# A change to a kernel

A Trainium2 kernel in raw Bass. Each change is traced through the code before it is run; then its result is given, and at the end why.

## The inputs

From the reference program:

~~~python
kernel_name = 'mk_vit_tower_postln_d1_tok_img768_r4_d5e3ba'
~~~

The reference program's inputs, by name, type and shape:

~~~text
x: float32 [64, 3, 96, 96]
L0_tok_W: float32 [192, 768]
L0_tok_b: float32 [192]
L0_attn_w_qkv: float32 [192, 576]
L0_attn_w_proj: float32 [192, 192]
L0_attn_b_proj: float32 [192]
L0_attn_temperature: float32 [12, 1, 1]
L0_ffn_input_ids: int32 [1, 512]
L0_ffn_gate_w: float32 [192, 8]
L0_ffn_gate_bias: float32 [8]
L0_ffn_w1: float32 [8, 192, 768]
L0_ffn_w2: float32 [8, 768, 192]
L0_ffn_w3: float32 [8, 192, 768]
L0_ffn_w1s: float32 [192, 768]
L0_ffn_w2s: float32 [768, 192]
L0_ffn_w3s: float32 [192, 768]
~~~

## The kernel

This version passes the check below. Parts that the changes do not touch are left out, as marked.

~~~python
from contextlib import ExitStack
import numpy as np
import concourse.bass as bass
from concourse import mybir
ALU = mybir.AluOpType
ACT = mybir.ActivationFunctionType
AX = mybir.AxisListType
F32 = mybir.dt.float32
F16 = mybir.dt.float16
I32 = mybir.dt.int32
IMAGES, CHAN, SIDE, PATCH = 64, 3, 96, 16
GRID = SIDE // PATCH
# ... lines 13 to 15 left out
C = 192
# ... lines 17 to 23 left out
G = 8
GT = G * N
GROUPS = IMAGES // G
TM = 96
GTILES = GT // TM
E, I = 8, 768
IC = I // 128
# ... lines 31 to 42 left out
UPW = 2 * I
DNW = IC * C
STW = 2 * UPW + DNW
TAIL, MAIN, DOWN = 0, UPW, 2 * UPW
MAIN_LO, DOWN_LO = STW, STW + UPW
WF = STW + UPW + DNW
# ... lines 49 to 51 left out
SILU_S, CLIP_HI, CLIP_LO, H_S, Y_S = range(5)
NSC = 5
ROUTE_G = 20
ROUTE_GS = 9
# ... lines 56 to 72 left out
CON, CON_W = _columns([
    ("ident", 128), ("before", XT), ("eye", N), ("qmask", HH), ("omask", HH), ("rank8", E),
    ("rowid", SHT), ("padid", 1), ("steps", SHT), ("tileno", RTILES), ("upto", E * E), ("below", E * E)])
def build_program(nc, xT, params, consts, w_all, out, xbuf, dbuf, rbuf):
    ctx = ExitStack()
    def sb(name, shape, dt=F32):
        return ctx.enter_context(nc.sbuf_tensor(name, shape, dt))
    def sem(name):
        return ctx.enter_context(nc.semaphore(name))
    with ctx:
        W16 = sb("W16", [128, (E + 1) * WF], F16)
        stage = sb("stage", [128, STW])
        mains = stage[:, MAIN:STW], W16[:, E * WF:(E + 1) * WF].bitcast(F32)[:, 0:UPW + DNW]
        par = sb("par", [128, PAR_W])
        con = sb("con", [128, CON_W])
        wsq = sb("wsq", [128, 2])
        wstat = sb("wstat", [128, 4])
        wscale = sb("wscale", [128, 1])
        rscale = sb("rscale", [128, E + 1])
        shc = sb("shc", [128, NSC])
        tile_w = sb("tile_w", [1, RTILES], I32)
        sct = sb("sct", [128, NSC, RTILES])
        ones = sb("ones", [128, 128])
# ... lines 96 to 101 stand in the diff
        before16 = sb("before16", [128, XT], F16)
        both = sb("both", [128, SHT * E], F16)
        pos = sb("pos", [XT, 2, SHT], I32)
        wgt = sb("wgt", [XT, 2, SHT])
        slot_raw = sb("slot", [XT, RTILES * 2])
        slot_ys = sb("slot_ys", [XT, RTILES])
        fnm = sb("fnm", [128, SHT])
        fstats = sb("fstats", [128, SHT, 6])
        fmv = sb("fmv", [128, SHT, 2])
        fve = sb("fve", [128, SHT])
        frs = sb("frs", [128, SHT])
        A_SIZES = [("xin", (128, KI, GT)), ("hT", (HC, 2, G, 64)), ("qblk", (RT, 2, G, ROWS)), ("kT", (RT, 2, 2, GT)),
                   ("vv", (128, 4, C)), ("h0b", (HC, 2, GT)), ("S0", (ROWS, 16, 64)), ("S1", (ROWS, 16, 64)),
                   ("PT0", (128, 2, TRIPLES * ROWS)), ("PT1", (128, 2, TRIPLES * ROWS)), ("oT", (RT, 2, GT)),
                   ("tmask", (ROWS, 2, 2, N)), ("h1T", (HC, GTILES, 2, TM)), ("smax", (ROWS, 2, 16)),
                   ("ssum", (ROWS, 2, 16)), ("h1g", (TM, GTILES, C)), ("stats", (TM, GTILES, 6)),
                   ("mv", (TM, GTILES, 2)), ("veps", (TM, GTILES)), ("rstd", (TM, GTILES)), ("ntemp", (ROWS, TRIPLES))]
# ... lines 119 to 122 left out
        arena = sb("arena", [128, max(arena_w + HW, H_FROM + SHT * (HW + C))])
# ... lines 124 to 165 left out
        x16 = view(W16[:, E * WF + 2 * (UPW + DNW):(E + 1) * WF], (EARLY, HX))
        x32 = view(arena[:, f_at["hhT1"]:f_at["hhT1"] + EARLY * C], (EARLY, C))
        slot = view(slot_raw[:, :], (RTILES, 2))
        assert WF == SHT * C * 2
        fin = view(W16[:, WF:2 * WF].bitcast(F32), (SHT, C))
# ... lines 171 to 177 left out
        bank = [ctx.enter_context(nc.psum_tensor(f"bank{i}", [128, 512], F32)) for i in range(8)]
        wtotal = bank[5][:, 500:501]
        logits = bank[4][0:TM, 440:440 + GTILES * E]
        logits_last = bank[5][0:TM, 400:400 + GTILES * E]
        wtotal_last = bank[7][:, 500:501]
# ... lines 183 to 234 left out
        s_ext = sem("heads_partly_read")
        s_wmain = [sem(f"weights_main_in{i}") for i in range(2)]
        s_wtail = sem("weights_tail_in")
        s_wm = sem("weights_row_squares")
        s_wM = sem("weights_squares")
        s_wst = sem("weights_scale_steps")
        s_ws = sem("weights_scale")
        s_whi = sem("weights_hi")
        s_wlo = sem("weights_lo")
# ... lines 244 to 249 stand in the diff
        s_rin = sem("choices_in")
        s_route = sem("routing_chain")
        s_both = sem("both_choices")
        s_cnt = sem("counts_done")
        s_pos = sem("positions_ready")
        s_h1in = [sem(f"h1_in{q}") for q in range(3)]
        s_wgt = sem("choice_weights")
        s_mark = sem("second_choice_marked")
        s_scat = [sem(f"rows_dispatched{m}") for m in range(FLIGHT)]
        s_xl = [sem(f"x_in{i}") for i in range(2)]
# ... lines 260 to 271 left out
        s_hlo = sem("h_lo")
# ... lines 273 to 288 left out
        def wait_apart(eng, signal, count):
            count = count if isinstance(count, int) else eng.compute_val(count)
            eng.wait_ge(s_par, 32)
            eng.wait_ge(signal, count)
# ... lines 293 to 323 left out
        ZPART = RTILES // (GROUPS - 2)
# ... lines 325 to 334 left out
        def _(sp):
            def load_group(g):
                sp.dma_start(xin, xT[:, :, bass.ds(g * GT, GT)].rearrange("c p n -> p c n")).then_inc(s_xin, 16)
            def load_main(e, odd):
                sp.dma_start(mains[odd], w_all[bass.ds(e, 1), :, MAIN:STW]
                             .rearrange("o p n -> p (o n)")).then_inc(s_wmain[odd], 16)
            def load_tail(e):
                sp.dma_start(stage[:, TAIL:MAIN], w_all[bass.ds(e, 1), :, TAIL:MAIN]
                             .rearrange("o p n -> p (o n)")).then_inc(s_wtail, 16)
            def zero_rows(tile, tiles):
                sp.dma_start(dbuf[bass.ds(tile * XT, tiles * XT), :].rearrange("(t p) n -> p t n", p=128),
# ... lines 346 to 349 left out
            def store_group(g):
                sp.wait_ge(s_h1, g * GTILES + GTILES)
                sp.dma_start(xbuf[bass.ds(g * GT, GT), :].rearrange("(t p) n -> p t n", p=TM),
                             h1g).then_inc(s_h1o, 16)
            def store_choice(g):
                sp.wait_ge(s_rc, g + 1)
                sp.dma_start(rbuf[bass.ds(g * GT, GT), :].rearrange("(t p) n -> p t n", p=TM),
                             rout[:, :, :, :].rearrange("p t w e -> p t (w e)")).then_inc(s_rco, 16)
# ... lines 358 to 367 left out
            zero_rows(ZPART * (GROUPS - 2), RTILES - ZPART * (GROUPS - 2))
            zero_spare()
            def group(g, odd, load=True, choice=True, store=True, main=True):
# ... lines 371 to 375 left out
                if main:
                    wait_apart(sp, s_wlo, g * 2 + 2)
                    load_main(g + 2, odd)
                if choice:
# ... lines 380 to 383 left out
            group(0, 0, choice=False)
# ... lines 385 to 388 left out
            sp.wait_ge(s_tok, 2 * GROUPS)
            sp.wait_ge(s_h1o, 16 * (GROUPS - 3))
            sp.dma_start(x32, xbuf[0:EARLY * XT, :].rearrange("(k p) n -> p k n", p=XT)).then_inc(s_x32, 16)
            group(GROUPS - 2, 0, load=False)
# ... lines 393 to 396 left out
            def shared_rows(n):
                if isinstance(n, int):
                    return x16[:, n, :] if n < EARLY else h16[:, n, 0:HX]
                return h16_raw.bitcast(F16)[:, bass.ds(n * DX, HX)]
# ... lines 401 to 410 left out
            def last_choices():
                sp.wait_ge(s_rc, GROUPS)
                at = (GROUPS - 1) * GT
                for t in range(GTILES):
                    done = 0
                    while done < TM:
                        k, p = divmod(at + t * TM + done, XT)
                        n = min(TM - done, XT - p)
                        sp.dma_start(R3[p:p + n, k, :, :].rearrange("p w e -> p (w e)"),
                                     rout[done:done + n, t, :, :].rearrange("p w e -> p (w e)")).then_inc(s_rlast, 16)
# ... lines 421 to 424 left out
            group(GROUPS - 1, 1, load=False, store=False, choice=False, main=False)
# ... lines 426 to 428 left out
            sp.wait_ge(s_h1o, 16 * (GROUPS - 2))
            sp.wait_ge(s_pj, GROUPS * GTILES)
            load_h1(0)
            sp.wait_ge(s_lgr, GROUPS)
            load_h1(1)
            sp.wait_ge(s_h1o, 16 * GROUPS)
# ... lines 435 to 471 left out
        def _(pe):
# ... lines 473 to 508 left out
            def scores(g, h, between=None, routing=False):
# ... lines 510 to 513 left out
                for tp in range(2):
                    for b in range(4):
# ... lines 516 to 525 left out
                        if h == 0 and n == 7:
                            weights_sum(g, wtotal)
# ... lines 528 to 558 left out
            def proj(g):
                pe.wait_ge(s_oT, g * 4 + 4)
                pe.wait_ge(s_h0b, g + 1)
                for t in range(GTILES):
# ... lines 563 to 570 left out
            def router_T(g, b0=2):
                pe.wait_ge(s_h1, g * GTILES + GTILES)
                for t in range(GTILES):
# ... lines 574 to 579 left out
            def router_tile(g, t, o, scores_read):
# ... lines 581 to 587 left out
                if t == GTILES - 1:
                    m.then_inc(s_lg, 1)
            def weights_sum(e, o):
                pe.wait_ge(s_wm, e * 2 + 2)
                for part in range(2):
                    m = pe.matmul(o, ones[:, :], wsq[:, part:part + 1], start=(part == 0), stop=(part == 1),
                                  skip_group_check=True)
                m.then_inc(s_wM, 1)
# ... lines 596 to 607 left out
            def U(i, b, off, parts_n=(0, 1), parts_k=(0, 1)):
                if 0 in parts_k:
                    wait_apart(pe, s_xl[b], x_landed(i, b))
                for n in parts_n:
                    for k in parts_k:
# ... lines 613 to 615 left out
                        parts = ((0, 0, MAIN), (0, 0, MAIN_LO), (1, 0, MAIN), (0, 1, TAIL), (1, 1, TAIL))
                        for z, (lo, tail, at) in enumerate(parts):
                            m = pe.matmul(bank[2 * k + n][:, 0:I // 2], xT16[:, b, lo, tail, :],
                                          W16[:, bass.ds(off + at + col, I // 2)],
                                          start=(z == 0), stop=(z == len(parts) - 1))
                        m.then_inc(s_ud, 1)
            def D(i, b, off):
                pe.wait_ge(s_hT16[b], (i - b) * 8 + 16)
                pe.wait_ge(s_y[b], i - b + 2)
                for ic in range(IC):
                    for z, (lo, at) in enumerate(((0, DOWN), (0, DOWN_LO), (1, DOWN))):
                        m = pe.matmul(bank[6 + b][:, 0:C], hhT[b][:, ic // 3, lo, ic % 3, :], W16[:, bass.ds(off + at + ic * C, C)],
# ... lines 628 to 631 left out
            def expert_of(i):
                return pe.value_load(tile_w[0:1, bass.ds(i - SH1, 1)], min_val=0, max_val=E * WF)
            def step(i, b, prev, cur):
                cur = cur(i)
                U(i, b, cur)
                if not (isinstance(i, int) and i < 2):
                    D(i - 2, b, prev(i - 2))
            pe.wait_ge(s_ones, 1)
            for n in range(WARM):
                pe.matmul(bank[7][:, 0:128], ones[:, :], ones[:, :], start=True, stop=True)
# ... lines 642 to 651 left out
            def group(g, start=False, last=False):
                scores(g, 0, None if last else embed(g + 1, 0))
                if not start:
                    router_T(g - 1)
                scores(g, 1, None if last else embed(g + 1, 1), routing=not start)
                probsT(g, 0)
                if not last:
                    project(g + 1, 0)
                heads(g, 0)
                if not last:
                    project(g + 1, 1)
                probsT(g, 1)
                if not last:
                    values(g + 1, (0,))
                heads(g, 1)
                if not last:
                    values(g + 1, (1,))
                    pe.wait_ge(s_k, g * 4 + 8)
                else:
                    U(0, 0, 0, parts_k=(0,))
                proj(g)
                if last:
                    U(0, 0, 0, parts_k=(1,))
            group(0, start=True)
            with pe.Fori(1, GROUPS - 1) as g:
                group(g)
            group(GROUPS - 1, last=True)
# ... lines 679 to 686 stand in the diff
            pe.wait_ge(s_wlo, 2 * (E + 1))
            for i in (SH1, SH1 + 1):
                step(i, i % 2, shared, expert_of)
            fours_from(pe, SH1 + 2, SH2, lambda i, b: step(i, b, expert_of, expert_of))
            for i in (SH2, SH2 + 1):
                step(i, i % 2, expert_of, shared)
            fours_from(pe, SH2 + 2, ALLT - 1, lambda i, b: step(i, b, shared, shared))
            step(ALLT - 1, (ALLT - 1) % 2, shared, shared)
            for i in (ALLT - 2, ALLT - 1):
                D(i, i % 2, 0)
        @block.scalar
        def _(act):
            AC = nc.scalar
            def hT_out(g, parts=(0, 1)):
                if not first(g) and 0 in parts:
                    act.wait_ge(s_h0b, g)
                for mt in parts:
                    act.wait_ge(s_tok, g * 2 + mt + 1)
                    AC.activation(hT[:, mt, :, 0:N], bank[mt][0:HC, 0:GT].rearrange("p (b n) -> p b n", b=G),
                                  ACT.Identity, bias=P("btok")[0:HC, mt:mt + 1]).then_inc(s_hT, 1)
            def q_out(g):
                for tp in range(2):
                    act.wait_ge(s_qk, g * 4 + 1 + tp)
                    for hh in range(HH):
                        m = AC.activation(qblk[:, tp].rearrange("p b (h n) -> p h b n", h=HH)[:, hh],
# ... lines 712 to 714 left out
            def k_out(g):
                for tp in range(2):
                    act.wait_ge(s_qk, g * 4 + 3 + tp)
                    for j, (lo, hi) in enumerate(((0, 64), (64, RT))):
                        AC.copy(kT[lo:hi, tp, j, :], bank[6 + tp][lo:hi, 0:GT]).then_inc(s_k, 1)
            def v_out(g):
                for half in range(2):
                    act.wait_ge(s_vd, g * 2 + half + 1)
                    AC.copy(vv[:, half * 2:half * 2 + 2, :],
                            bank[half][:, 0:2 * C].rearrange("p (a n) -> p a n", a=2)).then_inc(s_v, 1)
            def exps(g, h):
                act.wait_ge(s_sub, g * 2 + h + 1)
                AC.activation(S[h][:, :, 0:N], S[h][:, :, 0:N], ACT.Exp).then_inc(s_ex, 1)
            def probsT_out(g, h):
                for pair in range(2):
                    act.wait_ge(s_T, g * 4 + h * 2 + pair + 1)
                    AC.copy(PT[h][:, pair, :], bank[2 + pair][:, 0:TRIPLES * ROWS]).then_inc(s_PT, 1)
            def h1T_out(g, b0=2):
                act.wait_ge(s_hTd, g * 2 + 1)
                AC.copy(h1T[:, 0:2, :, :], bank[b0][0:HC, 0:4 * TM]
                        .rearrange("p (t c n) -> p t c n", t=2, c=2)).then_inc(s_h1T, 1)
                act.wait_ge(s_hTd, g * 2 + 2)
                AC.copy(h1T[:, 2, :, :], bank[b0 + 1][0:HC, 0:2 * TM]
                        .rearrange("p (c n) -> p c n", c=2)).then_inc(s_h1T, 1)
            def logits_out(g, src=logits):
# ... lines 740 to 742 left out
                AC.activation(rl[:, 1, :], src, ACT.Abs).then_inc(s_ra, 1)
                AC.copy(rl[:, 0, :], src).then_inc(s_lgr, 1)
                act.wait_ge(s_ra, g * 3 + 1)
                AC.activation(rl[:, 2, :], rl[:, 1, :], ACT.Exp, scale=-1.0).then_inc(s_ra, 1)
            def softplus_ln(g):
                act.wait_ge(s_ra, g * 3 + 2)
                AC.activation(rl[:, 3, :], rl[:, 2, :], ACT.Ln, bias=ones[0:TM, 0:1]).then_inc(s_ra, 1)
            def weights_hi(e, odd, parts=(0, 1)):
                wait_apart(act, s_ws, e + 1)
                for part in parts:
# ... lines 753 to 767 stand in the diff
                AC.activation(x16[:, :, C:2 * C1], x32[:, :, C1:C], ACT.Copy, scale=XS).then_inc(s_x16h, 1)
            def rows_hi(q):
                lo, hi = BATCHES[q]
                act.wait_ge(s_h1in[q], 16)
                AC.activation(h16[:, lo:hi, 0:C], h1[:, lo:hi, :], ACT.Copy, scale=XS)
                AC.activation(h16[:, lo:hi, C:2 * C1], h1[:, lo:hi, C1:C], ACT.Copy, scale=XS).then_inc(s_h16h, 1)
            def group(g, odd, start=False, last=False):
                if not start:
                    h1T_out(g - 1)
                if not last:
                    hT_out(g + 1, (0,))
                exps(g, 0)
                weights_hi(g, odd, (0,))
                if last:
                    early_hi()
                if not last:
# ... lines 784 to 786 left out
                weights_hi(g, odd, (1,))
                exps(g, 1)
                probsT_out(g, 0)
                if not last:
# ... lines 791 to 794 left out
                if not last:
                    k_out(g + 1)
                    v_out(g + 1)
                    weights_squares(g + 1, 1 - odd)
            def scale(i, c):
                if isinstance(i, int) and (i < SH1 or i >= SH2):
                    return shc[:, c:c + 1]
                return sct[:, c, bass.ds(i - SH1, 1)]
            def silu(i, col):
                for n in range(2):
                    if not first(i):
                        act.wait_ge(s_h, i * 2 + n - 1)
                    wait_apart(act, s_ud, n + 1 if first(i) else i * 4 + 2 * n + 1)
                    AC.activation(sg[:, n * (I // 2):(n + 1) * (I // 2)], bank[n][:, 0:I // 2], ACT.Silu,
                                  scale=col).then_inc(s_sg, 1)
            def h_hi(i, b, col):
                for q in range(2):
# ... lines 812 to 814 left out
                    AC.activation(hsp[b][:, q, 0, :], up[:, q * (I // 2):(q + 1) * (I // 2)], ACT.Copy,
                                  scale=col).then_inc(s_hhi, 1)
            def y_out(i, b, reused=True):
# ... lines 818 to 821 left out
                AC.activation(yy[:, b, :], bank[6 + b][:, 0:C], ACT.Copy,
                              scale=slot_ys[:, bass.ds(i - SH1, 1)]).then_inc(s_y[b], 2)
            def final_norm(q):
# ... lines 825 to 827 left out
                for k in range(lo, hi):
                    m = AC.activation(rows[:, k, :], rows[:, k, :], ACT.Identity, scale=frs[:, k:k + 1],
                                      bias=fnm[:, k:k + 1])
                m.then_inc(s_fn, 1)
            def step(i, b, cur):
                silu(i, scale(i, SILU_S) if cur else shc[:, SILU_S:SILU_S + 1])
                h_hi(i, b, scale(i, H_S) if cur else shc[:, H_S:H_S + 1])
# ... lines 835 to 838 left out
            k_out(0)
            v_out(0)
            weights_squares(0, 0)
            group(0, 0, start=True)
            group(1, 1)
            with act.Fori(0, 2) as it:
                group(it * 2 + 2, 0)
                group(it * 2 + 3, 1)
            group(6, 0)
            group(GROUPS - 1, 1, last=True)
# ... lines 849 to 865 stand in the diff
            def shared_out(lo, hi):
                for k in (hi - 2, hi - 1):
                    act.wait_ge(s_y[k % 2], y_done(k))
                AC.dma_start(xbuf[lo * XT:hi * XT, :].rearrange("(k p) n -> p k n", p=XT),
                             acc[:, lo:hi, :]).then_inc(s_ao, 16)
            act.wait_ge(s_pos, 2)
            for i in range(SH1, SH1 + 4):
                step(i, i % 2, True)
                if i == SH1:
                    shared_out(0, SH1 // 2)
# ... lines 876 to 879 left out
            def routed(i, b):
                step(i, b, True)
                y_out(i - 2, b)
            tiles_from(act, SH1 + 4, SH2, routed)
            for i in (SH2, SH2 + 1):
                step(i, i % 2, False)
                y_out(i - 2, i % 2)
            tiles_from(act, SH2 + 2, ALLT - 1, lambda i, b: step(i, b, False))
            step(ALLT - 1, (ALLT - 1) % 2, False)
# ... lines 889 to 891 left out
        def _(dve):
            V = nc.vector
            def mask_max(g, h):
# ... lines 895 to 897 left out
                for tp in range(2):
                    m = V.tensor_tensor(by_bank[:, tp],
                                        bank[4 + 2 * h + tp][0:ROWS, 0:8 * N].rearrange("p (b j m) -> p b j m", b=4, j=2),
                                        tmask[:, :, tp, :].rearrange("p j (o m) -> p o j m", o=1)
                                        .to_broadcast([ROWS, 4, 2, N]), ALU.mult)
# ... lines 903 to 908 left out
            def normalise(g, h):
                dve.wait_ge(s_sr, g * 2 + h + 1)
                p = S[h][:, :, 0:N]
                V.tensor_tensor(p, p, ssum[:, h, :].rearrange("p (s o) -> p s o", o=1).to_broadcast([ROWS, 16, N]),
                                ALU.mult).then_inc(s_pn[h], 1)
            def sums(g, h):
                dve.wait_ge(s_ex, g * 2 + h + 1)
                V.tensor_reduce(ssum[:, h, :], S[h][:, :, 0:N], AX.X, ALU.add).then_inc(s_su, 1)
                dve.wait_ge(s_su, g * 2 + h + 1)
                V.reciprocal(ssum[:, h, :], ssum[:, h, :]).then_inc(s_sr, 1)
            def heads_out(g, h, between=lambda: None):
                for r in range(2):
                    dve.wait_ge(s_O, g * 4 + h * 2 + r + 1)
                for k in range(HH):
                    for r in range(2):
# ... lines 924 to 927 left out
                        if k == 0:
                            V.tensor_scalar(dst, src, msk, None, ALU.mult).then_inc(s_ext, 1)
                        else:
                            dve.wait_ge(s_ext, g * 8 + h * 4 + (k - 1) * 2 + r + 1)
                            V.scalar_tensor_tensor(out=dst, in0=src, scalar=msk, in1=dst, op0=ALU.mult,
                                                   op1=ALU.add).then_inc(s_ext if k < HH - 1 else s_oT, 1)
                        between()
            def norm(g, between):
                for t in range(GTILES):
                    dve.wait_ge(s_pj, g * GTILES + min(2 * (t // 2) + 2, GTILES))
                    V.bn_stats(stats[:, t, :], bank[6 + t // 2][0:TM, (t % 2) * C:(t % 2 + 1) * C]).then_inc(s_st, 1)
                    between()
                for t in range(GTILES):
                    wait_apart(dve, s_st, g * GTILES + t + 1)
                    V.bn_aggr(mv[:, t, :], stats[:, t, :]).then_inc(s_ag, 1)
                    between()
                dve.wait_ge(s_ag, g * GTILES + GTILES)
                V.tensor_scalar(veps, mv[:, :, 1], EPS, None, ALU.add).then_inc(s_var, 1)
# ... lines 946 to 950 left out
                for t in range(GTILES):
                    V.tensor_scalar(h1g[:, t, :], bank[6 + t // 2][0:TM, (t % 2) * C:(t % 2 + 1) * C],
                                    mv[:, t, 0:1], rstd[:, t:t + 1], ALU.subtract, ALU.mult).then_inc(s_h1, 1)
            def split_lo(out, src, done):
                for at, a in ((2 * C1, 0), (2 * C1 + C, C1)):
                    m = V.scalar_tensor_tensor(out=out[:, :, at:at + C - a], in0=src[:, :, a:C], scalar=XS,
                                               in1=out[:, :, a:C], op0=ALU.mult, op1=ALU.subtract)
                m.then_inc(done, 1)
            def early_lo():
                dve.wait_ge(s_x16h, 1)
                split_lo(x16, x32, s_x16)
            def rows_lo(q):
# ... lines 963 to 969 stand in the diff
                def step(ins):
                    n[0] += 1
                    ins.then_inc(s_rg, 1)
                e, ln, d, z, sp = (rl[:, i, :] for i in (2, 3, 4, 5, 6))
                cube = lambda i: rl[:, i, :].rearrange("p (t e) -> p t e", t=GTILES)
                over_t = lambda v: v.rearrange("p (o e) -> p o e", o=1).to_broadcast([TM, GTILES, E])
                over_e = lambda v: v.rearrange("p (t o) -> p t o", o=1).to_broadcast([TM, GTILES, E])
                dve.wait_ge(s_lgr, g + 1)
                dve.wait_ge(s_ra, g * 3 + 3)
                step(V.tensor_scalar(d, e, 1.0, -1.0, ALU.add, ALU.add))
                yield
                before()
                step(V.tensor_scalar(z, d, 0.0, None, ALU.is_equal))
                yield
                before()
                step(V.tensor_tensor(d, d, z, ALU.add))
                yield
                before()
                step(V.reciprocal(d, d))
                yield
                step(V.tensor_tensor(z, z, e, ALU.mult))
                yield
                before()
                step(V.tensor_tensor(d, d, e, ALU.mult))
                yield
                before()
                step(V.tensor_tensor(d, d, ln, ALU.mult))
                yield
                before()
                step(V.tensor_tensor(d, d, z, ALU.add))
                yield
                before()
# ... lines 1002 to 1007 stand in the diff
                    yield
                    before()
                    step(V.tensor_reduce(rtop[:, 0, :], cube(7), AX.X, ALU.max))
                    yield
                    before()
                    step(V.tensor_tensor(cube(8), cube(7), over_e(rtop[:, 0, :]), ALU.is_equal))
                    yield
                    before()
                    step(V.tensor_tensor(cube(8), cube(8), over_t(K("rank8")[0:TM]), ALU.mult))
                    yield
                    before()
                    step(V.tensor_reduce(rtop[:, 1, :], cube(8), AX.X, ALU.max))
                    yield
                    before()
                    m = V.tensor_tensor(rout[:, :, c, :], cube(8), over_e(rtop[:, 1, :]), ALU.is_equal)
                    if c == 0:
                        step(m)
                        yield
                        before()
                        step(V.scalar_tensor_tensor(out=cube(7), in0=rout[:, :, 0, :], scalar=-BIG, in1=cube(7),
                                                    op0=ALU.mult, op1=ALU.add))
                    else:
                        m.then_inc(s_rc, 1)
                assert n[0] == ROUTE_G
            def weights_scale(e, total):
                dve.wait_ge(s_wM, e + 1)
                V.tensor_scalar(wstat[:, 0:1], total, 2.0 ** -120, None, ALU.max).then_inc(s_wst, 1)
                dve.wait_ge(s_wst, e * 4 + 1)
                V.tensor_scalar(wstat[:, 1:2].bitcast(I32), wstat[:, 0:1].bitcast(I32), 1, 0x3F800000,
                                ALU.logical_shift_right, ALU.bitwise_and).then_inc(s_wst, 1)
                dve.wait_ge(s_wst, e * 4 + 2)
                V.tensor_scalar(wstat[:, 2:3], wstat[:, 1:2], 2.0 ** 64, None, ALU.mult).then_inc(s_wst, 1)
                dve.wait_ge(s_wst, e * 4 + 3)
                V.tensor_copy(rscale[:, bass.ds(e, 1)], wstat[:, 2:3])
                V.reciprocal(wstat[:, 3:4], wstat[:, 2:3]).then_inc(s_wst, 1)
                dve.wait_ge(s_wst, e * 4 + 4)
                V.tensor_scalar(wscale[:, 0:1], wstat[:, 3:4], WS, None, ALU.mult).then_inc(s_ws, 1)
            def weights_lo_main(e, odd):
                dve.wait_ge(s_whi, e * 2 + 1)
                V.scalar_tensor_tensor(out=W16[:, bass.ds(e * WF + STW, UPW + DNW)], in0=mains[odd],
                                       scalar=wscale[:, 0:1], in1=W16[:, bass.ds(e * WF + MAIN, UPW + DNW)],
                                       op0=ALU.mult, op1=ALU.subtract).then_inc(s_wlo, 1)
            def weights_lo_tail(e):
                dve.wait_ge(s_whi, e * 2 + 2)
                tail = W16[C2:128, bass.ds(e * WF + TAIL, UPW)]
                V.scalar_tensor_tensor(out=tail, in0=stage[C2:128, TAIL:MAIN], scalar=wscale[C2:128, 0:1], in1=tail,
                                       op0=ALU.mult, op1=ALU.subtract).then_inc(s_wlo, 1)
            def scale_columns(cols, r, q, done):
                V.tensor_scalar(cols(SILU_S), r, 1.0 / (XS * WS), None, ALU.mult)
                V.tensor_scalar(cols(CLIP_HI), q, LIMIT * XS * WS, None, ALU.mult)
                V.tensor_scalar(cols(CLIP_LO), q, -LIMIT * XS * WS, None, ALU.mult)
                V.tensor_scalar(cols(H_S), r, HS / (XS * WS), None, ALU.mult)
                V.tensor_scalar(cols(Y_S), r, 1.0 / (HS * WS), None, ALU.mult).then_inc(done, 1)
            def group(g, odd, start=False, last=False):
                steps = iter(()) if start else choice(g - 1)
                def between(count=1):
                    for _ in range(count):
                        next(steps, None)
                mask_max(g, 0)
                weights_scale(g, wtotal)
                sums(g, 0)
                mask_max(g, 1)
                sums(g, 1)
                normalise(g, 1)
                if last:
                    early_lo()
                heads_out(g, 0)
# ... lines 1075 to 1082 stand in the diff
                return sct[:, c, bass.ds(i - SH1, 1)]
            def h_lo(i, b, col):
                for q in range(2):
                    dve.wait_ge(s_hhi, i * 2 + q + 1)
                    V.scalar_tensor_tensor(out=hsp[b][:, q, 1, :], in0=up[:, q * (I // 2):(q + 1) * (I // 2)], scalar=col,
                                           in1=hsp[b][:, q, 0, :], op0=ALU.mult, op1=ALU.subtract).then_inc(s_hlo, 1)
            def up_h(i, hi, lo):
                for n in range(2):
                    part = slice(n * (I // 2), (n + 1) * (I // 2))
                    if not first(i):
                        dve.wait_ge(s_hlo, i * 2 + n - 1)
                    dve.wait_ge(s_ud, n + 3 if first(i) else i * 4 + 2 * n + 2)
                    V.tensor_scalar(up[:, part], bank[2 + n][:, 0:I // 2], hi, lo, ALU.min, ALU.max).then_inc(s_up, 1)
                    dve.wait_ge(s_up, i * 2 + n + 1)
                    dve.wait_ge(s_sg, i * 2 + n + 1)
                    V.scalar_tensor_tensor(out=up[:, part], in0=sg[:, part], scalar=SILU_LIMIT, in1=up[:, part],
                                           op0=ALU.min, op1=ALU.mult).then_inc(s_h, 1)
            def y_add(i, t, chosen=False):
                b = i % 2
                row = acc[:, bass.ds(t, 1), :].rearrange("p o n -> p (o n)")
# ... lines 1103 to 1105 left out
                if chosen or t < SH1:
                    m = V.scalar_tensor_tensor(out=row, in0=bank[6 + b][:, 0:C], scalar=shc[:, Y_S:Y_S + 1],
                                               in1=fin[:, t, :] if chosen else row, op0=ALU.mult, op1=ALU.add)
                else:
                    m = V.tensor_scalar(row, bank[6 + b][:, 0:C], shc[:, Y_S:Y_S + 1], None, ALU.mult)
                m.then_inc(s_y[b], 2)
            def step(i, b, cur, aside=None):
                if aside:
                    aside()
                if cur:
                    up_h(i, scale(i, CLIP_HI), scale(i, CLIP_LO))
                else:
                    up_h(i, shc[:, CLIP_HI:CLIP_HI + 1], shc[:, CLIP_LO:CLIP_LO + 1])
                h_lo(i, b, scale(i, H_S) if cur else shc[:, H_S:H_S + 1])
            dve.wait_ge(s_par, 32)
            V.tensor_copy(before16[:, :], K("before"))
            V.tensor_scalar(ntemp, P("temp")[0:ROWS], -1.0, None, ALU.mult).then_inc(s_ntemp, 1)
            dve.wait_ge(s_ntemp, 1)
            for tp in range(2):
                for j in range(2):
                    t = 2 * tp + j
                    V.tensor_scalar(tmask[:, j, tp, :], K("eye")[0:ROWS], ntemp[:, t:t + 1], 1.0,
                                    ALU.mult, ALU.add).then_inc(s_ntemp, 1)
# ... lines 1129 to 1131 left out
            scale_columns(lambda c: shc[:, c:c + 1], wstat[:, 2:3], wstat[:, 3:4], s_shc)
# ... lines 1133 to 1135 left out
            group(GROUPS - 1, 1, last=True)
# ... lines 1137 to 1149 left out
            def both_choices():
                dve.wait_ge(s_rin, 32)
                dve.wait_ge(s_rlast, 16 * 5)
                V.tensor_tensor(both[:, :].rearrange("p (k e) -> p k e", k=SHT), chosen[0], chosen[1],
                                ALU.add).then_inc(s_both, 1)
            def positions():
# ... lines 1156 to 1161 left out
                link(V.tensor_tensor(ge, count.rearrange("p (e o) -> p e o", o=1).to_broadcast([XT, E, SHT]),
                                     K("steps").rearrange("p (o s) -> p o s", o=1).to_broadcast([XT, E, SHT]), ALU.is_gt))
                link(V.tensor_reduce(nt, ge, AX.X, ALU.add))
                link(V.tensor_tensor(sq, nt.rearrange("p (o f) -> p o f", o=1).to_broadcast([XT, E, E]),
                                     K("below").rearrange("p (e f) -> p e f", e=E), ALU.mult))
                link(V.tensor_reduce(base, sq, AX.X, ALU.add))
                link(V.tensor_tensor(rows[:, 0:SHT, :], rows[:, 0:SHT, :], over_k(base), ALU.add))
                for c in range(2):
                    link(V.tensor_tensor(cube(2 + c), chosen[c], rows[:, 0:SHT, :], ALU.mult), wait=(c == 1))
                for c in range(2):
                    link(V.tensor_reduce(posf[c], cube(2 + c), AX.X, ALU.add), wait=(c == 1))
# ... lines 1173 to 1175 left out
            def tile_tables():
                sq = routing(3 * SE + 3 * SE, E, E)
                link(V.tensor_tensor(sq, nt.rearrange("p (o f) -> p o f", o=1).to_broadcast([XT, E, E]),
                                     K("upto").rearrange("p (e f) -> p e f", e=E), ALU.mult))
                link(V.tensor_reduce(ends, sq, AX.X, ALU.add))
# ... lines 1181 to 1185 left out
                link(V.tensor_reduce(idx, own, AX.X, ALU.add))
                link(V.tensor_scalar(idx, idx, float(E - 1), None, ALU.min))
                link(V.tensor_scalar(r[0:1], idx[0:1], float(WF), float(WF), ALU.mult, ALU.add))
                link(V.tensor_copy(tile_w[:, :], r[0:1]))
                link(V.tensor_scalar(idx, idx, -1.0, float(E), ALU.mult, ALU.add))
                link(V.tensor_tensor(hot, over(K("rank8")), per(idx), ALU.is_equal))
                dve.wait_ge(s_ws, E + 1)
                link(V.tensor_tensor(hot, hot, over(rscale[:, 1:E + 1]), ALU.mult))
                link(V.tensor_reduce(r, hot, AX.X, ALU.add))
                link(V.reciprocal(q, r))
                scale_columns(lambda c: sct[:, c, :], r, q, s_pos)
            def weights_of_choices():
                for c in range(2):
                    link(V.tensor_tensor(cube(4), chosen[c], score, ALU.mult))
                    link(V.tensor_reduce(wgt[:, c, :], cube(4), AX.X, ALU.add))
                link(V.tensor_tensor(posf[0], wgt[:, 0, :], wgt[:, 1, :], ALU.add))
                link(V.tensor_scalar(posf[0], posf[0], 1e-6, None, ALU.max))
                link(V.reciprocal(posf[0], posf[0]))
                V.memset(h16_pad, 0.0).then_inc(s_y[0], 2)
                V.tensor_copy(h16_id, K("rowid"))
                V.tensor_tensor(h16_w, wgt[:, 0, :], posf[0], ALU.mult)
# ... lines 1207 to 1224 stand in the diff
            rows_lo(1)
            y_add(0, 0)
            for i in range(3, STRAIGHT):
                step(i, i % 2, False)
                if i == 3:
                    rows_lo(2)
                elif i == 5:
                    weights_lo_tail(E)
                elif i == 6:
                    weights_lo_main(E, 0)
# ... lines 1235 to 1238 left out
            for i in (SH1, SH1 + 1):
                step(i, i % 2, True)
                y_add(i - 2, i - 2)
            tiles_from(dve, SH1 + 2, SH2, lambda i, b: step(i, b, True))
            def finish(q):
# ... lines 1244 to 1258 left out
                V.tensor_scalar(fve[:, lo:hi], fmv[:, lo:hi, 1], EPS, None, ALU.add).then_inc(s_fv, 1)
            def mean_rstd(q):
                lo, hi = NORMS[q]
                dve.wait_ge(s_fr, q + 1)
                V.scalar_tensor_tensor(out=fnm[:, lo:hi], in0=fmv[:, lo:hi, 0], scalar=-1.0, in1=frs[:, lo:hi],
                                       op0=ALU.mult, op1=ALU.mult).then_inc(s_fnm, 1)
            def last_norm():
                lo, hi = NORMS[-1]
                dve.wait_ge(s_fr, len(NORMS))
                for k in range(lo, hi):
                    m = V.tensor_scalar(acc[:, k, :], acc[:, k, :], fmv[:, k, 0:1], frs[:, k:k + 1],
                                        ALU.subtract, ALU.mult)
                m.then_inc(s_fnl, 1)
            for i in range(SH2, ALLT):
                step(i, i % 2, False)
# ... lines 1274 to 1286 left out
        def _(pool):
            PO = nc.gpsimd
            PO.memset(ones[:, :], 1.0).then_inc(s_ones, 1)
# ... lines 1290 to 1296 left out
            def h0b_out(g):
                before = None if first(g) else pool.compute_val(g * GTILES)
# ... lines 1299 to 1301 left out
                for mt in range(2):
                    for half in range(2):
                        m = PO.tensor_scalar(
                            h0b[:, mt, half * 4 * N:(half + 1) * 4 * N].rearrange("p (r a n) -> p r a n", r=2, a=2),
                            hT[:, mt, half * 4:half * 4 + 4, 0:N].rearrange("p (a r) n -> p r a n", a=2),
                            P("bproj")[0:HC, mt:mt + 1], None, ALU.add)
                m.then_inc(s_h0b, 1)
            def normalise(g, h):
                pool.wait_ge(s_sr, g * 2 + h + 1)
                s = S[h][:, :, 0:N]
                PO.tensor_tensor(s, s, ssum[:, h, :].rearrange("p (s o) -> p s o", o=1).to_broadcast([ROWS, 16, N]),
                                 ALU.mult).then_inc(s_pn[h], 1)
            def scores_sqrt(g):
                pool.wait_ge(s_rg, g * ROUTE_G + ROUTE_GS)
                if not first(g):
                    wait_apart(pool, s_rco, g * 16)
                PO.tensor_tensor(rout[:, :, 2, :], rl[:, 6, :].rearrange("p (t e) -> p t e", t=GTILES),
                                 phalf[:, :].rearrange("p (t e) -> p t e", t=GTILES), ALU.pow).then_inc(s_rs, 1)
            def group(g, start=False, last=False):
                normalise(g, 0)
                if not start:
                    scores_sqrt(g - 1)
                pool.wait_ge(s_var, g + 1)
                PO.tensor_tensor(rstd, veps, mhalf[0:TM, 0:GTILES], ALU.pow).then_inc(s_rstd, 1)
                if not last:
                    h0b_out(g + 1)
            h0b_out(0)
            group(0, start=True)
            group(1)
            with pool.Fori(2, GROUPS - 1) as g:
                group(g)
            group(GROUPS - 1, last=True)
            full, left = divmod((GROUPS - 1) * GT, XT)
            pool.wait_ge(s_rco, 16 * (GROUPS - 1))
            pool.wait_ge(s_tok, 2 * GROUPS)
            PO.dma_start(R3[:, 0:full].rearrange("p k w e -> p k (w e)"),
# ... lines 1338 to 1344 stand in the diff
            def dispatch(r):
                c, lo, hi = RUNS[r]
                for k in range(lo, hi):
                    n = c * SHT + k
                    if n < SHT and n % 6 == 0:
                        pool.wait_ge(s_h16, n // 6 + 1)
                    if n >= FLIGHT:
                        pool.wait_ge(s_scat[n % FLIGHT], landed(n, n % FLIGHT))
                    PO.indirect_dma_start(dbuf[:, :], bass.IndirectOffsetOnAxis(ap=pos[:, c, k:k + 1], axis=0),
                                          h16_raw[:, k * HW:(k + 1) * HW], None).then_inc(s_scat[n % FLIGHT], 16)
# ... lines 1355 to 1366 left out
            def store_slots(t):
# ... lines 1368 to 1372 left out
                PO.indirect_dma_start(xbuf[:, :], bass.IndirectOffsetOnAxis(ap=slot[:, t, 0:1].bitcast(I32), axis=0),
                                      yy[:, t % 2, :], None, compute_op=ALU.add).then_inc(s_yo[t % 2], 16)
# ... lines 1375 to 1378 left out
            def slot_scales(c):
                lo, hi = SLOTS[c]
                pool.wait_ge(s_sl[c], 16)
                PO.tensor_tensor(slot_ys[:, lo:hi], slot[:, lo:hi, 1], sct[:, Y_S, lo:hi], ALU.mult).then_inc(s_wy, hi - lo)
# ... lines 1383 to 1399 left out
            def add_chosen(lo, hi):
                PO.tensor_tensor(acc[:, lo:hi, :], acc[:, lo:hi, :], fin[:, lo:hi, :], ALU.add).then_inc(s_fa, 1)
# ... lines 1402 to 1430 left out
def kernel(x, L0_tok_W, L0_tok_b, L0_attn_w_qkv, L0_attn_w_proj, L0_attn_b_proj, L0_attn_temperature,
# ... lines 1432 to 1455 left out
    consts = _pack(CON, CON_W, 128, {
        "ident": np.eye(128, dtype=np.float32),
        "before": np.triu(np.ones((XT, XT), np.float32), 1),
# ... lines 1459 to 1464 left out
        "steps": np.broadcast_to(np.arange(SHT, dtype=np.float32) * XT, (128, SHT)),
        "tileno": np.broadcast_to(np.arange(RTILES, dtype=np.float32), (128, RTILES)),
        "upto": np.broadcast_to(np.tril(np.ones((E, E), np.float32)).reshape(-1), (128, E * E)),
# ... lines 1468 to 1474 left out
    down = w2.reshape(E + 1, IC, 128, C).transpose(0, 2, 1, 3).reshape(E + 1, 128, DNW)
# ... lines 1476 to 1489 left out
~~~

## The check

Each version is built for the chip and then run in the instruction-level simulator with its race detector on. The run must end, and the outputs must be finite and agree with the reference within bounds. A version can fail by a data race, a semaphore race, a deadlock, NaN or inf, wrong values, a read of memory that it has not written, or a refusal by the build. The simulator fills memory that was never written with NaN and refuses most reads of bytes that still belong to an earlier tile.

## Change 1, to the kernel above

~~~diff
--- before.py
+++ after.py
@@ -96,6 +96,7 @@
         mhalf = sb("mhalf", [128, 3 * E])
         phalf = sb("phalf", [TM, GTILES * E])
         rl = sb("rl", [TM, 12, GTILES * E])
+        table = sb("table", [128, 2])
         rtop = sb("rtop", [TM, 2, GTILES])
         rout = sb("rout", [TM, GTILES, 3, E])
         ones16 = sb("ones16", [128, XT], F16)
@@ -244,6 +245,8 @@
         s_ra = sem("softplus_act")
         s_rg = sem("choice_chain")
         s_rs = sem("sqrt_ready")
+        s_sq = sem("last_root_guess")
+        s_root = sem("last_root_steps")
         s_rc = sem("choice_ready")
         s_rco = sem("choice_out")
         s_rlast = sem("last_choices_in")
@@ -679,8 +682,8 @@
             router_T(GROUPS - 1, 4)
             for t in range(GTILES):
                 router_tile(GROUPS - 1, t, logits_last, None)
+            weights_sum(E, wtotal_last)
             step(1, 1, shared, shared)
-            weights_sum(E, wtotal_last)
             counts()
             tiles_from(pe, 2, SH1, lambda i, b: step(i, b, shared, shared))
             pe.wait_ge(s_pos, 2)
@@ -753,15 +756,17 @@
                     a, b, staged = ((MAIN, STW, mains[odd]), (TAIL, MAIN, stage[:, TAIL:MAIN]))[part]
                     AC.activation(W16[:, bass.ds(e * WF + a, b - a)], staged, ACT.Copy,
                                   scale=wscale[:, 0:1]).then_inc(s_whi, 1)
-            def weights_squares(e, odd):
+            def weights_squares(e, odd, parts=(0, 1)):
                 if isinstance(e, int) and e == E:
                     act.wait_ge(s_wlo, 2 * E)
-                wait_apart(act, s_wtail, e * 16 + 16)
-                AC.activation(W16[:, bass.ds(e * WF + TAIL, UPW)], stage[:, TAIL:MAIN], ACT.Square,
-                              accum_out=wsq[:, 1:2]).then_inc(s_wm, 1)
-                wait_apart(act, s_wmain[odd], e * 8 + 16 - 8 * odd)
-                AC.activation(W16[:, bass.ds(e * WF + MAIN, UPW + DNW)], mains[odd], ACT.Square,
-                              accum_out=wsq[:, 0:1]).then_inc(s_wm, 1)
+                if 0 in parts:
+                    wait_apart(act, s_wtail, e * 16 + 16)
+                    AC.activation(W16[:, bass.ds(e * WF + TAIL, UPW)], stage[:, TAIL:MAIN], ACT.Square,
+                                  accum_out=wsq[:, 1:2]).then_inc(s_wm, 1)
+                if 1 in parts:
+                    wait_apart(act, s_wmain[odd], e * 8 + 16 - 8 * odd)
+                    AC.activation(W16[:, bass.ds(e * WF + MAIN, UPW + DNW)], mains[odd], ACT.Square,
+                                  accum_out=wsq[:, 0:1]).then_inc(s_wm, 1)
             def early_hi():
                 act.wait_ge(s_x32, 16)
                 AC.activation(x16[:, :, 0:C], x32, ACT.Copy, scale=XS)
@@ -849,17 +854,22 @@
             act.wait_ge(s_shc, 1)
             act.wait_ge(s_h0b, GROUPS)
             silu(0, shc[:, SILU_S:SILU_S + 1])
+            AC.activation(table[:, 0:1], ones[:, 0:1], ACT.Exp)
+            weights_squares(E, 0, (1,))
             h1T_out(GROUPS - 1, 4)
+            weights_squares(E, 0, (0,))
             logits_out(GROUPS - 1, logits_last)
             softplus_ln(GROUPS - 1)
+            AC.activation(table[:, 1:2], ones[:, 0:1], ACT.Sqrt)
             h_hi(0, 0, shc[:, H_S:H_S + 1])
+            act.wait_ge(s_rg, (GROUPS - 1) * ROUTE_G + ROUTE_GS)
+            AC.activation(rl[:, 9, :], rl[:, 6, :], ACT.Sqrt).then_inc(s_sq, 1)
+            silu(1, shc[:, SILU_S:SILU_S + 1])
             rows_hi(0)
-            silu(1, shc[:, SILU_S:SILU_S + 1])
-            weights_squares(E, 0)
+            weights_hi(E, 0)
             h_hi(1, 1, shc[:, H_S:H_S + 1])
             rows_hi(1)
             silu(2, shc[:, SILU_S:SILU_S + 1])
-            weights_hi(E, 0)
             h_hi(2, 0, shc[:, H_S:H_S + 1])
             rows_hi(2)
             tiles_from(act, 3, SH1, lambda i, b: step(i, b, False))
@@ -963,7 +973,20 @@
                 lo, hi = BATCHES[q]
                 dve.wait_ge(s_h16h, q + 1)
                 split_lo(h16[:, lo:hi], h1[:, lo:hi], s_h16)
-            def choice(g):
+            def last_root():
+                dve.wait_ge(s_sq, 1)
+                dve.wait_ge(s_rco, 16 * (GROUPS - 1))
+                V.tensor_scalar(rl[:, 9, :], rl[:, 9, :], 1e-30, None, ALU.max).then_inc(s_root, 1)
+                dve.wait_ge(s_root, 1)
+                V.reciprocal(rl[:, 10, :], rl[:, 9, :]).then_inc(s_root, 1)
+                dve.wait_ge(s_root, 2)
+                V.scalar_tensor_tensor(out=rl[:, 10, :], in0=rl[:, 6, :], scalar=0.5, in1=rl[:, 10, :], op0=ALU.mult,
+                                       op1=ALU.mult).then_inc(s_root, 1)
+                dve.wait_ge(s_root, 3)
+                by_tile = [rl[:, i, :].rearrange("p (t e) -> p t e", t=GTILES) for i in (9, 10)]
+                V.scalar_tensor_tensor(out=rout[:, :, 2, :], in0=by_tile[0], scalar=0.5, in1=by_tile[1], op0=ALU.mult,
+                                       op1=ALU.add).then_inc(s_rs, 1)
+            def choice(g, root=lambda: None):
                 n = [0]
                 def before():
                     dve.wait_ge(s_rg, g * ROUTE_G + n[0])
@@ -1002,6 +1025,7 @@
                 step(V.scalar_tensor_tensor(out=sp, in0=rl[:, 0, :], scalar=0.0, in1=d, op0=ALU.max, op1=ALU.add))
                 assert n[0] == ROUTE_GS
                 yield
+                root()
                 dve.wait_ge(s_rs, g + 1)
                 step(V.tensor_tensor(cube(7), rout[:, :, 2, :], over_t(P("gbias")[0:TM]), ALU.add))
                 for c in range(2):
@@ -1075,8 +1099,7 @@
                 weights_lo_tail(g)
                 between(9)
                 heads_out(g, 1)
-                if not last:
-                    weights_lo_main(g, odd)
+                weights_lo_main(g, odd)
                 norm(g, between)
                 between(ROUTE_G)
             def scale(i, c):
@@ -1207,18 +1230,17 @@
                 V.tensor_tensor(wgt[:, 1, :], wgt[:, 1, :], posf[0], ALU.mult).then_inc(s_wgt, 1)
             CLIPS = shc[:, CLIP_HI:CLIP_HI + 1], shc[:, CLIP_LO:CLIP_LO + 1]
             up_h(0, *CLIPS)
-            weights_lo_main(GROUPS - 1, 1)
-            steps = choice(GROUPS - 1)
+            weights_scale(E, wtotal_last)
+            steps = choice(GROUPS - 1, last_root)
             def choose(count):
                 for _ in range(count):
                     next(steps, None)
-            choose(ROUTE_GS)
+            choose(ROUTE_G)
             h_lo(0, 0, shc[:, H_S:H_S + 1])
+            up_h(1, *CLIPS)
+            both_choices()
             rows_lo(0)
-            choose(ROUTE_G)
-            step(1, 1, False)
-            weights_scale(E, wtotal_last)
-            both_choices()
+            h_lo(1, 1, shc[:, H_S:H_S + 1])
             weights_of_choices()
             positions()
             step(2, 0, False)
@@ -1338,7 +1360,6 @@
                          rbuf[0:full * XT, :].rearrange("(k p) n -> p k n", p=XT)).then_inc(s_rin, 16)
             PO.dma_start(R3[0:left, full].rearrange("p w e -> p (w e)"),
                          rbuf[full * XT:full * XT + left, :]).then_inc(s_rin, 16)
-            scores_sqrt(GROUPS - 1)
             pool.wait_ge(s_zfill, 16 * GROUPS)
             pool.wait_ge(s_wgt, 1)
             pool.wait_ge(s_pos, 1)
~~~

### Trace

1. The hunks in order.
 - New SBUF `table` [128,2] F32; new semaphores `s_sq`, `s_root`.
 - PE tail: `weights_sum(E, wtotal_last)` moves before `step(1, 1, ...)`; it writes bank 7 column 500.
 - ACT: `weights_squares` gains `parts`; the tail runs part 1 and then part 0 around `h1T_out`, adds two table-priming activations into `table`, a Sqrt into `rl[:, 9, :]` that signals `s_sq`, and moves `silu(1)` and `weights_hi(E, 0)` up.
 - DVE: `last_root` is added, with a hook in `choice`; `weights_lo_main(g, odd)` also runs in the last group; the tail is reordered.
 - Pool: `scores_sqrt(GROUPS - 1)` is removed.

2. `table` takes 8 bytes per partition. The sum cannot be formed from the printed lines and growth is tiny. Two semaphores join a list that is partly unprinted; 256 exist. Neither column of `table` is read, and both writes come from ACT to separate columns. The input `ones[:, 0:1]` is set by Pool with `s_ones`; ACT already reads `ones` as a bias in `softplus_ln`, long after. Closed.

3. `weights_squares(E, 0, (1,))` comes first. It waits `s_wlo >= 2*E` only when called, under `isinstance(e, int) and e == E`. With E = 8 this is 16, or two increments for each of groups 0 to 7. Who makes the last one? Formerly `weights_lo_main(GROUPS - 1, 1)` ran after `up_h(0)`; now it runs inside `group(GROUPS-1, last=True)`, before `norm`. It waits `s_whi >= 7*2+1`, supplied by `weights_hi(7, odd, (0,))` in ACT's last group, early. So `s_wlo` reaches 16 before DVE's `norm(7)`. ACT's wait is therefore met without any later DVE work, and no cycle arises here.

4. Does the new position of `weights_lo_main(7, 1)` write anything live? It writes `W16[7*WF+STW ...]`, reading `mains[1]`, which is the `W16[:, E*WF:...]` bitcast to F32, 2*(UPW+DNW) F16 columns wide. `x16` begins at `E*WF + 2*(UPW+DNW)`, beyond it. The destination is expert 7's own low region. Closed by the indices.

5. The square of part 1 writes `W16[E*WF+MAIN, UPW+DNW]`, which overlays `mains[1]`. The wait on `s_wlo >= 16` covers the DVE read of `mains[1]`. Does the write reach `x16`? UPW = 1536, DNW = 6*192 = 1152, STW = 4224, WF = 4224+2688 = 6912; `x16` starts at offset 5376. MAIN..STW is 1536..4224, below 5376. Reads of `mains[0]` need stage MAIN loaded: `s_wmain[0] >= 8*16+16-0 = 144`... count e*8+16 = 64+16 = 80. Loads for odd=0 are e=0,2,4,6,8, five of 16, so 80. Correct. Tail: E*16+16 = 144, nine loads. Correct.

6. `s_wm` counts to 18 by either order, and `weights_sum(E)` waits for `E*2+2 = 18`. The order of parts changes `wsq` columns only: part 1 writes column 0, part 0 column 1. Must the earlier `weights_sum(7)` have read `wsq`? `s_wlo >= 16` implies `weights_scale(7)`, which waited `s_wM >= 8`. Ordered.

7. PE order now: `U(0)`, `router_T(7, 4)`, `router_tile`s, `weights_sum(E)`, then `step(1)`. `router_T` needs `s_h1`, from DVE `norm(7)`. ACT then runs `h1T_out(7, 4)` between square parts 1 and 0. `router_tile` needs `s_h1T`, supplied before part 0. `weights_sum` needs both squares, which ACT issues before `logits_out`. No ACT wait there depends on step 1: `silu(0)` needs `s_ud` from `U(0)`. No cycle.

8. Bank 7 column 500: `weights_sum` now writes it before `U(1)` rather than after. U writes `bank[2*k+n]`, banks 0 to 3; `D(0)` starts at step 2 in bank 6 and `D(1)` in bank 7 at step 3. The last prior writer of bank 7 is `proj(7)`: `bank[6 + t // 2]` with GTILES; N = 36, GT = 288, GTILES = 3, so t=2 uses bank 7. DVE's `norm` reads it and then signals `s_h1`, which `router_T` waits for at `g*3+3 = 24`. The read of bank 7 is thus finished before `weights_sum`. `weights_scale(E, wtotal_last)` waits `s_wM >= 9` and reads bank 7. Does PE write bank 7 concurrently? `D(1)` waits `s_y[1] >= 2`, with `s_hT16[1]`, itself dependent on `h_lo(1)`, which DVE issues after `weights_scale`. `counts()` banks are left out, but it follows `both_choices` through `s_both`, which also comes after `weights_scale` on the in-order DVE queue.

9. DVE tail: `up_h(0)` needs `s_ud >= 3` and 4 and `s_sg` 1 and 2. PE's last group gives the `U(0)` parts without the router. `weights_scale(E)` waits for `s_wM >= 9`: PE needs ACT squares and `h1T_out`; all precede any DVE tail dependence. `wscale` is overwritten: were its readers done? `weights_hi(7)` on ACT signalled `s_whi`, and DVE's `weights_lo_*` are its own earlier instructions. For DVE's own reads, `s_wM >= 9` derives from ACT's `s_wlo >= 16`, so they completed. `wstat` columns 2 and 3 were read by `scale_columns` for `shc` before the groups; `s_wst` waits e*4+1 = 33 and so on are consistent with 32 before.

10. `rl` rows: `last_root` uses rows 9 and 10 of 12. Does `choice` or `logits_out` use 9, 10? Printed uses are rows 0 to 8. Row 9 write by ACT Sqrt happens after `s_rg >= 7*20+9 = 149`; that count is reached when `sp` (row 6) lands. Is the `s_rg` value exact? Each of the nine steps waits for the previous count through `before()`, except two: the first, and, after `reciprocal`, `z*e`. By step 9 its predecessor's wait covers all. After 9, DVE blocks in `last_root` on `s_sq`, so 149 is not exceeded. ACT reads row 6 while nothing writes it.

11. Does ACT reach that Sqrt without a cycle? Before it: `logits_out(7)`, `softplus_ln(7)`, then `h_hi(0)`, needing `s_h` from `up_h(0)`, before the DVE block. DVE `choice` waits `s_lgr` and `s_ra` at 7*3+3 = 24, both issued earlier. `h_hi(0)` may also wait for transposition slots in the omitted lines 812 to 814; tile 0 has no prior user. Then `s_sq`. Closed.

12. `last_root`: clamp row 9 (`s_root` 1), reciprocal to row 10 (2), 0.5*x/s (3), then 0.5*s + that into `rout[:, :, 2, :]`, `s_rs` +1. This is Newton's step for sqrt; row 6 is softplus, non-negative. For zero: 1e-30 clamp, 0*1e30 = 0, finite. `s_rs` reaches 8 = g+1, the seven earlier increments coming from Pool. Two engines increment `s_rs`: is DVE's increment ordered after Pool's? DVE waited for `s_rs >= 7` in `choice(6)`. Closed. `rout` in flight: `s_rco >= 16*7 = 112` covers the store of choice 6, replacing the wait that Pool carried. The other columns of `rout` are written after, on DVE.

13. Is the `s_rco` total 112 attainable at that time? SP's `group(GROUPS-1, ...)` has choice=False; Pool itself waits `16*(GROUPS-1)` before its DMA, so seven increments exist, SP issuing the seventh after `s_rc >= 7`, in the DVE's last group. SP's own waits before it are in left-out lines. The old Pool wait on `s_rco` at `g*16 = 112` had the same value at a point that DVE also depended on through `s_rs`.

14. DVE then: `choose(ROUTE_G)` has 20 `next` calls. Yields: 8 in the chain, one after ROUTE_GS, then 5 + 1 + 5 or so; yields number 9+1+3+1+1+4 < 20 or near: c=0: yield before reduce, then after each of reduce, eq, mult, reduce, and after m = 6 — c=1: 1+4 = 5. Total 9+6+5 = 20 yields; finishing needs a 21st `next`. Count again: chain steps d, z, d+z, reciprocal, z*e, d*e, d*ln, d+z give 8 yields, and `sp` a ninth. For c=0: initial yield, after max, is_equal, mult, max-reduce, `step(m)`: 6. For c=1: initial yield, then 4. Total 20.

15. With 20 `next` calls, the generator halts at the 20th yield, before `m = V.tensor_tensor(rout[:, :, 1, :] ...)` with `s_rc`. But is the initial yield on each c preceded by a step? The listing shows each `yield` standing before a step, so c=0 has yields before max, is_equal, mult, max and `m`, which is five, plus one after `step(m)`. c=1 has five, the last before `m`. Total 9 + 5 + 1 + 5 = 20. The c=0 figure of 6 stands, but c=1 is 5, not 4.

16. Check by steps: `ROUTE_G` = 20 counts 9 + 1 + 6 + 4 = 20 steps, with the final `m.then_inc(s_rc, 1)` outside the count. Twenty `next` calls stop at yield 20, immediately before that last `m`. A 21st call is required. The old tail called 9 + 20 = 29. In the groups, `between(9)`, the six printed calls in `norm` and `between(ROUTE_G)` give at least 35. The new tail has `choose(ROUTE_G)` alone, and the printed lines through `step(2, 0, False)` call `choose` no more.

17. Consequence: `rout[:, :, 1, :]` for group 7 is never written and `s_rc` stops at 7. SP's `last_choices` begins with `sp.wait_ge(s_rc, GROUPS)`, 8. It therefore never issues the `s_rlast` DMAs, and `both_choices` waits `s_rlast >= 16 * 5` on DVE. The call order after it (`rows_lo(0)`, `h_lo(1)`) cannot run, and ACT, PE and Pool starve behind it.

18. Remaining: `weights_hi(E, 0)` follows `s_ws >= 9`, met before the block. `silu(1)` before `rows_hi(0)` waits on `s_h >= 1` and 2 and on `U(1)`; nothing is circular.

19. The root arithmetic and the semaphores around it hold. The certain fault is the single generator call that the merged `choose` loses: the last choice is never issued and its waiters stop on every schedule. The forecast is a hang.

Verdict before the run: it deadlocks (chance of passing: 4 in 100).

### Result

The version deadlocked.

~~~text
DeadlockException: Deadlock detected!
simulate(): machine quiescent with 53 timeline(s) still parked — deadlock:
  core 0 I-1109: parked on SemWait { wait: SyncWait { sync_type: semaphore, id: 160, ant_name: Some("both_choices"), wait_mode: sem_ge_imm, wait_value: Some(1), wait_reg: None }, receive_overhead_ns: 29 }
  core 0 I-1126: parked on Dev
~~~

## Trying a fix

Steps 16 and 17 found it. I-1109 is parked on `both_choices` (id 160) for 1, which DVE never signals, because `choose(ROUTE_G)` stops before `s_rc` reaches 8. The message is cut at I-1126. One further generator call must issue the last choice.

~~~diff
--- before.py
+++ after.py
@@ -1236,5 +1236,5 @@
                 for _ in range(count):
                     next(steps, None)
-            choose(ROUTE_G)
+            choose(ROUTE_G + 1)
             h_lo(0, 0, shc[:, H_S:H_S + 1])
             up_h(1, *CLIPS)
~~~

The generator has 20 yields, so call 21 issues the second `rout` choice and brings `s_rc` to 8; `last_choices` can then supply `s_rlast`. Further calls are not needed. The main risk is a hidden wait: `both_choices` now precedes `rows_lo(0)` and `h_lo(1)`, and the left-out SP lines may want one of these before `last_choices`. The step counts and the other semaphores are unchanged, so a pass is likelier than not. Chance of passing: 77 in 100.

The patched version passed the check.

The run confirms that one further generator call ends the deadlock and that no later fault shows in the simulator; the patched version was not run on a chip. The patch cures the fault and gives up nothing of the change: no wait is added and no hunk is taken back. The forecast's doubt about SP's left-out lines did not come true. The hunks were run only together, so none is proven singly.

## Why change 1 failed

The deciding rule is Python's: a generator runs what follows a yield only on the next call. The passing kernel was protected by surplus calls: it made 9 + 20 = 29 where 21 are needed, through `choose(ROUTE_GS)` and a later `choose(ROUTE_G)`. A chip would hang as well, because the waits are unsatisfiable in the emitted program; the Trainium skill's page on hangs names such waits as a usual cause.

The trace in hindsight. The verdict before the run was right. Step 16, with the recount in 15, decided it, and step 17 follows the missing increment to the wait on which the machine stops.

False figures, the first two mended in place: step 5 "8*16+16-0 = 144" for `s_wmain[0]`, where `e * 8 + 16 - 8 * odd` gives 80; step 14 "9+1+3+1+1+4 < 20 or near", which sums to 19, where the yields are 20; step 15 "c=1 is 5, not 4", where step 14 already had 5. Step 9 is likely also wrong that `scale_columns` read `wstat` for `shc` "before the groups": `weights_scale` fills those columns, and its printed calls stand in `group` and in the tail, so that read likely follows the call in group 0, in lines left out; the conclusion did not depend on it.

Steps 11 and 13 leaned on left-out lines 812 to 814 and SP's omitted waits. The patched version keeps the new root, squares and waits, so those doubts are settled for the simulator.

To carry over. When a change merges or removes calls that drive an instruction-emitting generator, count yields against `next` calls: work after the last yield needs one call more than there are yields, and a constant that counts increments may not include it.
